# A change to a kernel

A Trainium2 kernel in raw Bass. Each change is traced through the code before it is run; then its result is given, and at the end why.

## The inputs

The reference program's inputs, by name, type and shape:

~~~text
x: float32 [16, 128, 256]
ctx_512: float32 [16, 128, 64]
L0_ffn_wg_router: float32 [32, 256]
L0_ffn_w_gate: float32 [32, 256, 176]
L0_ffn_w_up: float32 [32, 256, 176]
L0_ffn_w_down: float32 [32, 176, 256]
L0_ffn_ws_gate: float32 [256, 352]
L0_ffn_ws_up: float32 [256, 352]
L0_ffn_ws_down: float32 [352, 256]
~~~

## The kernel

This version passes the check below. Parts that the changes do not touch are left out, as marked.

~~~python
from contextlib import ExitStack
import numpy as np
import concourse.bass as bass
from concourse import mybir
F32 = mybir.dt.float32
BF16 = mybir.dt.bfloat16
U32 = mybir.dt.uint32
I32 = mybir.dt.int32
ALU = mybir.AluOpType
ACT = mybir.ActivationFunctionType
X = mybir.AxisListType.X
P = 128
B, S, D = 16, 128, 256
T = B * S
KV, G, DH = 8, 4, 8
HEADS = KV * G
NEXP, TOPK, FF = 32, 6, 176
CAP = 2 * (T * TOPK // NEXP)
CAP_BLOCKS = CAP // P
PARTS = 6
KROWS = PARTS * DH
KPAD = 64
VPAD = 32
KH = KV // 2
SCALE = float(1.0 / np.sqrt(np.float32(DH)))
LN_EPS = 1e-5
NSHARED = 2
NE2 = NEXP + NSHARED
SH_TILES = NSHARED * B
MOE_TILES = (T * TOPK) // P + NEXP
BLOCKS = (NEXP - 1) * CAP_BLOCKS + MOE_TILES
ROWS = BLOCKS * P
TRASH = ROWS
PADROWS = T + P
GU = 2 * FF
F0, F1 = P, FF - P
def build(nc, x, ctx, wrT, wgu, wdn0, wdn1, out):
    n2_d = nc.dram_tensor("n2_rows", (PADROWS, D), F32, kind="Internal").ap()
    acc_d = [nc.dram_tensor(f"acc{i}", (PADROWS, D), F32, kind="Internal").ap() for i in range(2)]
    n2T_d = nc.dram_tensor("n2_transposed", (B, P, 2, P), F32, kind="Internal").ap()
    tab_d = nc.dram_tensor("pair_table", (ROWS + TOPK * T, 2), F32, kind="Internal").ap()
    es = ExitStack()
    with es:
        def sb(name, shape, dt=F32):
            return es.enter_context(nc.sbuf_tensor(name, shape, dt))
        def sem(name):
            return es.enter_context(nc.semaphore(name))
# ... lines 48 to 54 left out
        before = sb("before", [P, P])
# ... lines 56 to 59 left out
        thr = sb("thr", [P, CAP_BLOCKS])
        xq = sb("xq", [P, 2, D])
        xr = sb("xr", [P, 2, D])
        cb = sb("cb", [P, 2, KV * DH])
        hT = sb("n1_rem_or_hT", [P, 2, D])
        n1, rem = [hT[:, i, :].rearrange("p (h d) -> p h d", d=DH) for i in range(2)]
        krem = sb("krem", [P, KV, DH])
        qs = sb("qs", [P, HEADS, KPAD], BF16)
        ks = sb("ks", [P, KV, KPAD], BF16)
        vx = sb("vx", [P, 2, KV, VPAD])
        OT = sb("OT", [P, G * S])
        arena = sb("qT_or_xg_yy", [P, 8, D])
        qT = arena[:, :, :].rearrange("p a d -> p (a d)").bitcast(BF16).rearrange(
            "p (u k s) -> p u k s", u=2, k=KV // 2)
        xg, yy = arena[:, 0:4, :], arena[:, 4:8, :]
        kT = sb("kT", [P, 2, KV, S], BF16)
        nm = sb("nm", [P, G, KV])
        mm = sb("mm", [P, G, P], BF16)
# ... lines 78 to 84 left out
        ve1 = sb("ve1", [P, 1])
        rs1 = sb("rs1", [P, 1])
        nb1 = sb("nb1", [P, 1])
        st2 = sb("st2", [P, 6])
        mv2 = sb("mv2", [P, 2])
        ve2 = sb("ve2", [P, 1])
        rs2 = sb("rs2", [P, 1])
        nb2 = sb("nb2", [P, 1])
        den = sb("den", [P, 2, KH, G, 1])
        hh = sb("at_n2T_or_h", [P, 2, D])
        at = hh[:, 0, :].rearrange("p (h d) -> p h d", d=DH)
# ... lines 96 to 139 left out
        FCH = 8
        wflat = wgu_s[:, :, :, :].rearrange("p e c f -> p (e c f)")
        fa, fb = [wflat[:, i * B * D:(i + 1) * B * D].rearrange("p (c a d) -> p c a d", c=FCH, d=D)
                  for i in range(2)]
        ps = es.enter_context(nc.psum_tensor("ps", [P, 8, 512], F32))
        psb = ps[:, :, :].bitcast(BF16)
        SM, SE, CQ, OB, DB = 0, 2, 4, 5, 7
        XB, LB, GB, HB, YB = 0, 1, 2, 4, 6
        names = """held const_pool const_sel const_dve init_iota init_and init_add init_zero init_done wr_in ws_in w_in nt_st
        kc0 kc1 kc2 kc3 ks_ready vx_ready stat1 mean1 veps1 rstd1 nb1_ready n1_ready qcopy0 qrem qcopy1 qs_ready
        q_tr k_tr m_tr q_ev k_ev m_ev s1 s2 pv rowmax mm_hi mm_ready expd
        o_ev o_tr den_ready o_free x2_ready stat2 mean2 veps2 rstd2 nb2_ready n2_ready n2_tr n2_ev lg lgmax pexp
        rz_ready sc_ready top_ready tix_ready s6_ready s6e_ready r6_ready w_ready ixf_ready
# ... lines 153 to 157 left out
        sig = {n: sem(n) for n in names}
# ... lines 159 to 166 left out
        y_st = [sem(f"y_st{i}") for i in range(4)]
        f_in = [sem(f"f_in{i}") for i in range(FCH)]
        f_st = sem("f_st")
        NCONST_POOL = 8
        block = es.enter_context(nc.Block())
        def due(n):
            return not isinstance(n, int) or n > 0
        def settle(eng):
            eng.sem_inc(sig["held"], 1)
        def steps(eng, step):
            for b in range(-3, 2):
                step(b, b // 2, b % 2)
            with eng.Fori(1, B // 2 - 2) as h:
                for u in range(2):
                    step(2 * h + u, h, u)
            for b in range(B - 4, B + 2):
                step(b, b // 2, b % 2)
        def has(b, off):
            return not isinstance(b, int) or 0 <= b + off < B
        AHEAD = 4
        def tiles(eng, tile, first=0):
            for shared, count in ((True, SH_TILES), (False, MOE_TILES)):
                for r in range(first if shared else 0, 8):
                    tile(r, 0, r, shared)
                with eng.Fori(1, count // 8 - 1) as m:
                    for r in range(8):
                        tile(8 * m + r, m, r, shared)
                for r in range(8):
                    tile(count - 8 + r, count // 8 - 1, r, shared)
        def later(i, m, r, shared, k):
            if isinstance(i, int):
                if shared and i + k >= SH_TILES:
                    i, shared = i + k - SH_TILES, False
                else:
                    i = i + k
                return (i, i // 8, i % 8, shared) if i < MOE_TILES else None
            return (i + k, m + (r + k) // 8, (r + k) % 8, shared)
        def nth(i, shared):
            return i + 1 if shared else i + 1 + SH_TILES
        @block.sync
        def _(sp):
            def load_x(b, u):
                sp.dma_start(xq[:, u, :], x[bass.ds(b, 1), :, :].rearrange("a p d -> p (a d)")).then_inc(xq_in[u], 16)
            def load_c(b, u):
                sp.dma_start(cb[:, u, :], ctx[bass.ds(b, 1), :, :].rearrange("a p d -> p (a d)")).then_inc(c_in[u], 16)
            def load_xT(s, w):
                sp.dma_start(xT[:, w, :].rearrange("p (c t) -> p c t", c=2),
                             n2T_d[bass.ds(s, 1), :, :, :].rearrange("a p c t -> p (a c) t")).then_inc(xs_in[w], 16)
            def load_r(b, u):
                sp.dma_start(xr[:, u, :], x[bass.ds(b, 1), :, :].rearrange("a p d -> p (a d)")).then_inc(xr_in[u], 16)
# ... lines 217 to 221 left out
            sp.wait_ge(sig["init_zero"], 1)
            sp.dma_start(acc_d[1][T:PADROWS, :], zero).then_inc(sig["init_done"], 16)
            sp.dma_start(acc_d[0][T:PADROWS, :], zero).then_inc(sig["init_done"], 16)
            sp.dma_start(n2_d[T:PADROWS, :], zero).then_inc(sig["init_done"], 16)
            sp.wait_ge(sig["init_add"], 2)
# ... lines 227 to 231 left out
            def step(b, h, u):
                o = 1 - u
                if has(b, -1):
                    if due(b):
                        sp.wait_ge(sig["x2_ready"], b)
                    sp.dma_start(acc_d[0][bass.ds((b - 1) * P, P), :], x2[:, :]).then_inc(x2_st, 16)
                if has(b, 1):
                    load_r(b + 1, o)
                if has(b, -1):
                    if due(b):
                        sp.wait_ge(sig["n2_ready"], b)
                    sp.dma_start(n2_d[bass.ds((b - 1) * P, P), :], n2[:, :]).then_inc(n2_st, 16)
                if has(b, 0):
                    e = 2 * b
                    sp.dma_start(wgu_s[:, bass.ds(e, 2), :, :], wgu[:, bass.ds(e, 2), :, :]).then_inc(sig["w_in"], 16)
                    sp.dma_start(wdn0_s[:, bass.ds(e, 2), :], wdn0[:, bass.ds(e, 2), :]).then_inc(sig["w_in"], 16)
                    sp.dma_start(wdn1_s[:, bass.ds(e, 2), :], wdn1[:, bass.ds(e, 2), :]).then_inc(sig["w_in"], 16)
                if has(b, 4) and has(b, 2):
                    sp.wait_ge(sig["n1_ready"], b + 3)
                    load_x(b + 4, u)
                if has(b, 3) and has(b, 1):
                    sp.wait_ge(sig["vx_ready"], b + 2)
                    load_c(b + 3, o)
                if has(b, -1):
                    sp.wait_ge(sig["n2_ev"], b)
                    sp.dma_start(n2T_d[bass.ds(b - 1, 1), :, :, :].rearrange("a p c t -> p (a c) t"), n2T).then_inc(sig["nt_st"], 16)
                if isinstance(b, int) and b == B - 1:
                    sp.wait_ge(sig["pv"], KV * B)
                    sp.wait_ge(sig["nt_st"], 16 * (B - 1))
                    load_xT(0, 0)
                    load_xT(1, 1)
            steps(sp, step)
            sp.wait_ge(sig["nt_st"], 16 * B)
            def sequence(s, i):
                if not isinstance(s, int) or s + 2 < B:
                    sp.wait_ge(sig["gu"], 2 * s + 2)
                    load_xT(s + 2, i % 2)
                sp.wait_ge(sig["y_ready"], s + 1)
                sp.dma_start(acc_d[1][bass.ds(s * P, P), :], yy[:, i, :]).then_inc(ys_st[i], 16)
            with sp.Fori(0, B // 4 - 1) as m:
                for i in range(4):
                    sequence(4 * m + i, i)
            for i in range(4):
                sequence(B - 4 + i, i)
            fv = [a[0:T, :].rearrange("(c a p) d -> c p a d", p=P, c=FCH) for a in acc_d]
            ov = out.rearrange("(c a) p d -> c p a d", c=FCH)
            for i in (0, 2):
                sp.wait_ge(y_st[i], 16 * (MOE_TILES // 4))
            for c in range(FCH):
                sp.dma_start(fa[:, c, :, :], fv[0][c]).then_inc(f_in[c], 16)
            for i in (1, 3):
                sp.wait_ge(y_st[i], 16 * (MOE_TILES // 4))
            for c in range(FCH):
                sp.dma_start(fb[:, c, :, :], fv[1][c]).then_inc(f_in[c], 16)
            for c in range(FCH):
                sp.wait_ge(sig["fin_add"], c + 1)
                sp.dma_start(ov[c], fa[:, c, :, :]).then_inc(f_st, 16)
            sp.wait_ge(f_st, 16 * FCH)
        @block.gpsimd
        def _(pool):
            g = nc.gpsimd
            cp = sig["const_pool"]
            g.memset(idf[:, :], 0.0).then_inc(cp, 1)
            g.memset(idb[:, :], 0.0).then_inc(cp, 1)
            g.memset(before[:, :], 1.0).then_inc(cp, 1)
            g.memset(vx[:, :, :, :], 0.0).then_inc(cp, 1)
            g.iota(initi, [[1, BLOCKS]], base=0, channel_multiplier=BLOCKS % P).then_inc(sig["init_iota"], 1)
            pool.wait_ge(cp, 4)
            for m in (idf, idb):
                g.affine_select(out=m[:, :], in_=m[:, :], compare_op=ALU.not_equal, fill=1.0, base=0,
                                pattern=[[-1, P]], channel_multiplier=1).then_inc(cp, 1)
            g.affine_select(out=before[:, :], in_=before[:, :], compare_op=ALU.is_gt, fill=0.0, base=0,
                            pattern=[[1, P]], channel_multiplier=-1).then_inc(cp, 1)
            g.iota(lane[:, :], [[1, NEXP]], base=0, channel_multiplier=0, allow_small_or_imprecise_dtypes=True)
            g.iota(jcol[:, :], [[1, 1]], base=0, channel_multiplier=1, allow_small_or_imprecise_dtypes=True)
            g.iota(thr[:, :], [[P, CAP_BLOCKS]], base=0, channel_multiplier=0, allow_small_or_imprecise_dtypes=True)
            g.iota(tok[:, :], [[1, 1]], base=0, channel_multiplier=1, allow_small_or_imprecise_dtypes=True)
            g.iota(trc[:, :], [[T, TOPK]], base=TRASH, channel_multiplier=1, allow_small_or_imprecise_dtypes=True)
            g.memset(neghalf[:, :], -0.5)
            g.memset(vx[:, :, :, DH:DH + 1], 1.0).then_inc(cp, 1)
            def selector():
                cs = sig["const_sel"]
                g.memset(kvsel[:, :, :], 1.0).then_inc(cs, 1)
                ksv = kvsel[:, :, :].rearrange("p (a b) c -> p a b c", b=2)
                pool.wait_ge(cs, 1)
                g.affine_select(out=ksv, in_=ksv, compare_op=ALU.is_ge, fill=0.0, base=0,
                                pattern=[[-2, KV // 2], [-KPAD, 2], [0, P]], channel_multiplier=1).then_inc(cs, 1)
                pool.wait_ge(cs, 2)
                g.affine_select(out=ksv, in_=ksv, compare_op=ALU.is_ge, fill=0.0, base=1,
                                pattern=[[2, KV // 2], [KPAD, 2], [0, P]], channel_multiplier=-1).then_inc(cs, 1)
            def scatter(c, u):
                pool.wait_ge(sig["slot_ready"], c + 1)
                pool.wait_ge(sig["ids_ready"], c + 1)
                if isinstance(c, int) and c == 0:
                    pool.wait_ge(sig["init_done"], 16 * 4)
                settle(pool)
                for k in range(TOPK):
                    g.indirect_dma_start(tab_d, bass.IndirectOffsetOnAxis(ap=slot[:, u, k:k + 1], axis=0),
                                         dat[:, u, k, :], None).then_inc(pair_st[u], 16)
            def scale_bias(mv, ve, rs, nb, s0, s1, s2, n):
                settle(pool)
                g.tensor_scalar(ve[:, :], mv[:, 1:2], LN_EPS, None, ALU.add).then_inc(s0, 1)
                pool.wait_ge(s0, n)
                g.tensor_tensor(rs[:, :], ve[:, :], neghalf[:, :], ALU.pow).then_inc(s1, 1)
                pool.wait_ge(s1, n)
                settle(pool)
                g.tensor_scalar(nb[:, :], mv[:, 0:1], rs[:, :], -1.0, ALU.mult, ALU.mult).then_inc(s2, 1)
            def step(b, h, u):
                o = 1 - u
                if has(b, -1):
                    pool.wait_ge(sig["mean2"], b)
                    if due(b - 1):
                        pool.wait_ge(sig["n2_ready"], b - 1)
                    scale_bias(mv2, ve2, rs2, nb2, sig["veps2"], sig["rstd2"], sig["nb2_ready"], b)
                if has(b, 2):
                    n = b + 2
                    pool.wait_ge(c_in[u], 16 * (h + 2))
                    if due(n):
                        pool.wait_ge(sig["k_tr"], n)
                    c3 = cb[:, u, :].rearrange("p (k d) -> p k d", d=DH)
# ... lines 352 to 365 left out
                if has(b, 1):
                    if due(KV * b):
                        pool.wait_ge(sig["pv"], KV * b)
                    settle(pool)
                    g.tensor_copy(vx[:, o, :, 0:DH], cb[:, o, :].rearrange("p (k d) -> p k d", d=DH)
                                  ).then_inc(sig["vx_ready"], 1)
                if has(b, 3):
                    pool.wait_ge(sig["mean1"], b + 4)
                    if due(b + 3):
                        pool.wait_ge(sig["n1_ready"], b + 3)
                    scale_bias(mv1, ve1, rs1, nb1, sig["veps1"], sig["rstd1"], sig["nb1_ready"], b + 4)
                if isinstance(b, int) and b == -2:
                    selector()
# ... lines 379 to 383 left out
            def gather(i, m, r):
                if r % 4 == 0:
                    pool.wait_ge(sig["ixg_ready"], 2 * m + r // 4 + 1)
                if not isinstance(i, int) or i >= 4:
                    pool.wait_ge(sig["x_tr"], i - 3)
                settle(pool)
                g.indirect_dma_start(xg[:, r % 4, :], None, n2_d,
                                     bass.IndirectOffsetOnAxis(ap=ixg[:, r // 4, r % 4:r % 4 + 1], axis=0)
                                     ).then_inc(g_in[r % 4], 16)
            def add(i, m, r):
                pool.wait_ge(sig["y_ready"], i + 1 + B)
                if r % 4 == 0:
                    pool.wait_ge(sig["ixa_ready"], 4 * m + 2 * (r // 4) + 2)
                if r >= 2:
                    pool.wait_ge(y_st[(r - 2) % 4], 32 * m + 16 * ((r - 2) // 4 + 1))
                elif not isinstance(m, int) or m > 0:
                    pool.wait_ge(y_st[r + 2], 32 * m)
                settle(pool)
                g.indirect_dma_start(acc_d[r % 2], bass.IndirectOffsetOnAxis(ap=ixa[:, r // 4, r % 4:r % 4 + 1], axis=0),
                                     yy[:, r % 4, :], None, compute_op=ALU.add).then_inc(y_st[r % 4], 16)
            pool.wait_ge(sig["blk_ready"], 1)
# ... lines 405 to 414 left out
            def tile(i, m, r):
                if not isinstance(i, int) or i + AHEAD < MOE_TILES:
                    gather(i + AHEAD, m + (r + AHEAD) // 8, (r + AHEAD) % 8)
                add(i, m, r)
            for r in range(8):
                tile(r, 0, r)
            with pool.Fori(1, MOE_TILES // 8 - 1) as m:
                for r in range(8):
                    tile(8 * m + r, m, r)
            for r in range(8):
                tile(MOE_TILES - 8 + r, MOE_TILES // 8 - 1, r)
        @block.scalar
        def _(act):
            a = nc.scalar
            def silu(i, m, r, shared):
                w, n = r % 2, nth(i, shared)
                act.wait_ge(sig["gu"], n)
                if not isinstance(n, int) or n > 2:
                    act.wait_ge(sig["h_ready"], n - 2)
                a.activation(sg[:, w, :], ps[:, GB + w, 0:FF], ACT.Silu).then_inc(sig["sg_ready"], 1)
            def step(b, h, u):
                o = 1 - u
                if has(b, 0):
                    act.wait_ge(sig["m_tr"], b + 1)
                    if due(KV * b):
                        act.wait_ge(sig["s2"], KV * b)
                    a.activation(mT[:, :], psb[:, DB, 0:G * S], ACT.Copy).then_inc(sig["m_ev"], 1)
                if has(b, -1):
                    act.wait_ge(sig["pv"], KV * b)
                    act.wait_ge(sig["o_tr"], 2 * b - 1)
                    a.activation(OT[:, :], ps[:, OB + 1, :], ACT.Copy).then_inc(sig["o_ev"], 1)
                for kv in range(KV):
                    if has(b, 0):
                        n = KV * b + kv
                        act.wait_ge(sig["s2"], n + 1)
                        if due(n - 1):
                            act.wait_ge(sig["pv"], n - 1)
                        a.activation(pr[:, kv % 2, :], ps[:, SE + kv % 2, :], ACT.Exp,
                                     scale=SCALE).then_inc(sig["expd"], 1)
                    if kv == 0 and has(b, 1):
                        act.wait_ge(sig["q_tr"], 2 * (b + 1) + 2)
                        a.activation(qT[:, o, 2:4, :], psb[:, CQ, :], ACT.Copy).then_inc(sig["q_ev"], 1)
                    if kv == 1 and has(b, 2):
                        act.wait_ge(sig["n1_ready"], b + 3)
                        a.activation(qs[:, :, 0:3 * DH].rearrange("p h (j d) -> p h j d", d=DH),
                                     n1.unsqueeze(2).broadcast_to([P, HEADS, 3, DH]),
                                     ACT.Copy).then_inc(sig["qcopy0"], 1)
                    if kv == 3 and has(b, 2):
                        act.wait_ge(sig["qrem"], b + 3)
                        a.activation(qs[:, :, 3 * DH:5 * DH].rearrange("p h (j d) -> p h j d", d=DH),
                                     rem.unsqueeze(2).broadcast_to([P, HEADS, 2, DH]),
                                     ACT.Copy).then_inc(sig["qcopy1"], 1)
                    if kv == 4 and has(b, -1):
                        act.wait_ge(sig["nb2_ready"], b)
                        if due(16 * (b - 1)):
                            act.wait_ge(n2_st, 16 * (b - 1))
                        a.activation(n2[:, :], x2[:, :], ACT.Identity, bias=nb2[:, :],
                                     scale=rs2[:, :]).then_inc(sig["n2_ready"], 1)
                    if kv == 5 and has(b, 0):
                        act.wait_ge(sig["pv"], KV * b + KH)
                        if due(2 * b):
                            act.wait_ge(sig["o_tr"], 2 * b)
                        a.activation(OT[:, :], ps[:, OB, :], ACT.Copy).then_inc(sig["o_ev"], 1)
                    if kv == 5 and has(b, 2):
                        act.wait_ge(sig["q_tr"], 2 * (b + 2) + 1)
                        if isinstance(b, int) and b == -2:
                            act.wait_ge(sig["init_done"], 16 * 4)
                        a.activation(qT[:, u, 0:2, :], psb[:, CQ, :], ACT.Copy).then_inc(sig["q_ev"], 1)
                    if kv == 5 and has(b, -1):
                        act.wait_ge(sig["n2_tr"], b)
                        if due(b - 1):
                            act.wait_ge(sig["lg"], b - 1)
                            act.wait_ge(sig["nt_st"], 16 * (b - 1))
                        a.activation(n2T[:, :, :], ps[:, DB, 0:D], ACT.Copy).then_inc(sig["n2_ev"], 1)
                    if kv == 6 and has(b, 3):
                        act.wait_ge(sig["nb1_ready"], b + 4)
                        if due(b + 3):
                            act.wait_ge(sig["qrem"], b + 3)
                        a.activation(n1[:, :, :].rearrange("p (g k) d -> p k g d", g=G),
                                     xq[:, o, :].rearrange("p (k g d) -> p k g d", k=KV, g=G), ACT.Identity,
                                     bias=nb1[:, :], scale=rs1[:, :]).then_inc(sig["n1_ready"], 1)
                    if kv == 6 and has(b, 2):
                        act.wait_ge(sig["k_tr"], b + 3)
                        a.activation(kT[0:KPAD, u, 0:KV:2, :], psb[0:KPAD, CQ, 0:KV // 2 * S].rearrange("p (k s) -> p k s", s=S),
                                     ACT.Copy)
                    if kv == 6 and has(b, -1):
                        act.wait_ge(sig["lgmax"], b)
                        a.activation(pe_[:, :], ps[:, DB, 0:NEXP], ACT.Exp, bias=nlm[:, :],
                                     accum_out=zs[:, :]).then_inc(sig["pexp"], 1)
                    if kv == 7 and has(b, 2):
                        a.activation(kT[KPAD:P, u, 1:KV:2, :], psb[KPAD:P, CQ, 0:KV // 2 * S].rearrange("p (k s) -> p k s", s=S),
                                     ACT.Copy).then_inc(sig["k_ev"], 1)
                    if kv == 6 and isinstance(b, int) and b == B:
                        silu(0, 0, 0, True)
            steps(act, step)
            def result(i, m, r, shared):
                if shared:
                    q = r // 2
                    act.wait_ge(sig["dn"], i + 1)
                    if not isinstance(m, int) or m > 0:
                        act.wait_ge(ys_st[q], 16 * m)
                    a.activation(yy[:, q, :], ps[:, YB + q % 2, 0:D], ACT.Copy).then_inc(sig["y_ready"], 1)
                    return
                act.wait_ge(sig["dn"], nth(i, shared))
                if r % 4 == 0:
                    act.wait_ge(sig["ixa_ready"], 4 * m + 2 * (r // 4) + 2)
                if not isinstance(i, int) or i >= 4:
                    act.wait_ge(y_st[r % 4], 32 * m + 16 * (r // 4))
                else:
                    act.wait_ge(ys_st[i], 16 * (B // 4))
                a.activation(yy[:, r % 4, :], ps[:, YB + r % 2, 0:D], ACT.Copy,
                             scale=wj[:, r // 4, r % 4:r % 4 + 1]).then_inc(sig["y_ready"], 1)
            def tile(i, m, r, shared):
                w, n = r % 2, nth(i, shared)
                act.wait_ge(sig["h_tr"], n)
                if not isinstance(n, int) or n > 2:
                    act.wait_ge(sig["dn"], n - 2)
                a.activation(hT[:, w, :], ps[:, HB + w, 0:D], ACT.Copy).then_inc(sig["hT_ready"], 1)
                nx = later(i, m, r, shared, 1)
                if nx:
                    silu(*nx)
                if not shared or r % 2 == 1:
                    result(i, m, r, shared)
            tiles(act, tile)
        @block.tensor
        def _(pe):
# ... lines 541 to 543 left out
            def q_transposes(b, half):
                for pr_ in range(2):
                    for g in range(G):
                        pair = 2 * half + pr_
                        h0 = g * KV + 2 * pair
                        last = t.transpose(psb[:, CQ, (pr_ * G + g) * S:(pr_ * G + g + 1) * S],
                                           qs[:, h0:h0 + 2, :].rearrange("p h k -> p (h k)"), idb[:, :])
                last.then_inc(sig["q_tr"], 1)
            def x_transpose(i, m, r):
                pe.wait_ge(g_in[r % 4], 32 * m + 16 * (r // 4 + 1))
                for c in range(2):
                    last = t.transpose(ps[:, XB, c * P:(c + 1) * P], xg[:, r % 4, c * P:(c + 1) * P], idf[:, :])
                last.then_inc(sig["x_tr"], 1)
            def expert_of(j):
                return nc.values_load(etab[0:1, bass.ds(j, 1)], engines=(mybir.EngineType.PE,), min_val=0, max_val=NE2 - 1,
                                      skip_runtime_bounds_check_because="a sum of 31 comparisons, or one of the shared halves")
            def gate_up(i, m, r, shared, e):
# ... lines 561 to 568 left out
                for c in range(2):
                    last = t.matmul(ps[:, GB + w, 0:GU], x[:, c * P:(c + 1) * P],
                                    wgu_s[:, bass.ds(e, 1), c, :].rearrange("p a f -> p (a f)"),
                                    start=(c == 0), stop=(c == 1))
                last.then_inc(sig["gu"], 1)
            def tile_list(i):
                if i == 1:
                    pe.wait_ge(sig["run_ready"], B)
                    t.matmul(ps[:, LB, 0:NEXP], ones[:, :], run[:, 0, :], start=True, stop=True).then_inc(sig["cnt"], 1)
                if i == 5:
                    pe.wait_ge(sig["ej_ready"], 1)
                    t.matmul(ps[0:1, LB, 0:P], ej[:, :], idf[:, :], start=True, stop=True).then_inc(sig["et_mm"], 1)
                if i == 24:
                    pe.wait_ge(sig["w_in"], 16 * 3 * (NEXP // 2))
                    pe.wait_ge(sig["et_ready"], 1)
                    pe.wait_ge(sig["g2_in"], 16)
                    for c in range(2):
                        last = t.transpose(ps[:, LB, c * P:(c + 1) * P], g2[:, :, c], idf[:, :])
                    last.then_inc(sig["idt_tr"], 1)
            def h_transpose(i, m, r, shared):
                w = r % 2
                if shared and isinstance(i, int) and i < 2:
                    pe.wait_ge(sig["h_pad"], i + 1)
                pe.wait_ge(sig["h_ready"], nth(i, shared))
                for c in range(2):
                    last = t.transpose(ps[:, HB + w, c * P:(c + 1) * P], hh[:, w, c * P:(c + 1) * P], idf[:, :])
                last.then_inc(sig["h_tr"], 1)
            def down(i, m, r, shared, e):
                w, n = r % 2, nth(i, shared)
                bank = YB + (r // 2 % 2 if shared else w)
                first, last_one = (w == 0, w == 1) if shared else (True, True)
                pe.wait_ge(sig["hT_ready"], n)
                if isinstance(n, int) and n == 3:
                    pe.wait_ge(sig["pp_ready"], B)
                t.matmul(ps[:, bank, 0:D], hT[:, w, 0:P],
                         wdn0_s[:, bass.ds(e, 1), :].rearrange("p a f -> p (a f)"), start=first, stop=False)
                t.matmul(ps[:, bank, 0:D], hT[0:F1, w, P:2 * P],
                             wdn1_s[:, bass.ds(e, 1), :].rearrange("p a f -> p (a f)"), start=False, stop=last_one).then_inc(sig["dn"], 1)
            expert = {}
            def tile(i, m, r, shared):
                if shared:
                    if isinstance(i, int):
                        tile_list(i)
                    expert[0] = NEXP + r % 2
                nx, nx2 = later(i, m, r, shared, 1), later(i, m, r, shared, 2)
                if nx:
                    expert[1] = NEXP + (r + 1) % 2 if nx[3] else expert_of(nx[0])
                if not shared and r == 0 and (not isinstance(i, int) or i > 0):
                    expert[0] = expert_of(i)
                h_transpose(i, m, r, shared)
                if nx:
                    gate_up(*nx, expert[1])
                if nx2 and not nx2[3]:
                    x_transpose(*nx2[:3])
                down(i, m, r, shared, expert[0])
                expert[0] = expert[1]
            def o_transposes(half):
                for g in range(G):
                    last = t.transpose(ps[:, OB + half, g * S:(g + 1) * S], OT[:, g * S:(g + 1) * S], idf[:, :])
                last.then_inc(sig["o_tr"], 1)
            def step(b, h, u):
                o = 1 - u
                if has(b, -1):
                    pv(b - 1, KV - 1, o)
                if isinstance(b, int) and b == B + 1:
                    tile(0, 0, 0, True)
                if has(b, 0):
                    pe.wait_ge(sig["mm_ready"], b + 1)
                    if due(b - 1):
                        pe.wait_ge(sig["pexp"], b - 1)
                    for g in range(G):
                        last = t.transpose(psb[:, DB, g * S:(g + 1) * S], mm[:, g, :], idb[:, :])
                    last.then_inc(sig["m_tr"], 1)
                for kv in range(KV):
                    pair = kv // 2
                    if has(b, 1):
                        n = KV * (b + 1) + kv
                        if due(n - 1):
                            pe.wait_ge(sig["rowmax"], n - 1)
                        if kv == 0:
                            pe.wait_ge(sig["k_ev"], b + 2)
                        if kv == KH:
                            pe.wait_ge(sig["q_ev"], 2 * (b + 1) + 2)
                        for g in range(G):
                            last = t.matmul(ps[:, SM + kv % 2, g * S:(g + 1) * S],
                                            qT[:, o, pair, g * S:(g + 1) * S], kT[:, o, kv, :], start=True, stop=True)
                        last.then_inc(sig["s1"], 1)
                    if has(b, 0):
                        n = KV * b + kv
                        if due(n - 1):
                            pe.wait_ge(sig["expd"], n - 1)
                        if kv == 0:
                            pe.wait_ge(sig["m_ev"], b + 1)
                            if isinstance(b, int) and b == 0:
                                pe.wait_ge(sig["const_sel"], 3)
                        t.matmul(ps[:, SE + kv % 2, :], kT[:, u, kv, :], qT[:, u, pair, :],
                                 start=True, stop=False)
                        t.matmul(ps[:, SE + kv % 2, :], kvsel[:, kv, :], mT[:, :],
                                 start=False, stop=True).then_inc(sig["s2"], 1)
                    if kv == 0 and has(b, 1):
                        q_transposes(b + 1, 1)
                    if kv == 0 and has(b, -1):
                        pe.wait_ge(sig["o_ev"], 2 * b)
                        o_transposes(1)
                    if kv == 2 and has(b, -2):
                        pe.wait_ge(sig["mk_ready"], b - 1)
                        if not has(b, 0):
                            pe.wait_ge(sig["pexp"], b - 1)
                        t.matmul(ps[:, DB, 0:NEXP], before[:, :], mk[:, :], start=True, stop=False)
                        t.matmul(ps[:, DB, 0:NEXP], ones[:, :], run[:, u, :],
                                 start=False, stop=True).then_inc(sig["pos"], 1)
                    if kv >= 1 and has(b, 0):
                        pv(b, kv - 1, u)
                    if kv == 5 and has(b, 2):
                        pe.wait_ge(sig["qs_ready"], b + 3)
                        if due(2 * (b + 2)):
                            pe.wait_ge(sig["q_ev"], 2 * (b + 2))
                        q_transposes(b + 2, 0)
                    if kv == 5 and has(b, -1):
                        pe.wait_ge(sig["n2_ready"], b)
                        if due(b - 1):
                            pe.wait_ge(sig["pp_ready"], b - 1)
                        for c in range(2):
                            last = t.transpose(ps[:, DB, c * P:(c + 1) * P], n2[:, c * P:(c + 1) * P], idf[:, :])
                        last.then_inc(sig["n2_tr"], 1)
                    if kv == 6 and has(b, 0):
                        pe.wait_ge(sig["o_ev"], 2 * b + 1)
                        o_transposes(0)
                    if kv == 6 and has(b, 2):
                        pe.wait_ge(sig["ks_ready"], b + 3)
                        pe.wait_ge(sig["q_ev"], 2 * (b + 2) + 1)
                        for pair in range(KV // 2):
                            last = t.transpose(psb[:, CQ, pair * S:(pair + 1) * S],
                                               ks[:, 2 * pair:2 * pair + 2, :].rearrange("p h k -> p (h k)"), idb[:, :])
                        last.then_inc(sig["k_tr"], 1)
                    if kv == 6 and isinstance(b, int) and b == B:
                        pe.wait_ge(sig["ws_in"], 16 * 3)
                        gate_up(0, 0, 0, True, NEXP)
                    if kv == 6 and has(b, -1):
                        pe.wait_ge(sig["n2_ev"], b)
                        if isinstance(b, int) and b == 1:
                            pe.wait_ge(sig["wr_in"], 16)
                        for c in range(2):
                            last = t.matmul(ps[:, DB, 0:NEXP], n2T[:, c, :], wr_s[:, c, :],
                                            start=(c == 0), stop=(c == 1))
                        last.then_inc(sig["lg"], 1)
            def pv(b, kv, u):
                half, p0 = kv // KH, VPAD * (kv % KH)
                pe.wait_ge(sig["expd"], KV * b + kv + 1)
                if kv % KH == 0:
                    if due(2 * b + half - 1):
                        pe.wait_ge(sig["o_free"], 2 * b + half - 1)
                    if kv == 0:
                        pe.wait_ge(sig["vx_ready"], b + 1)
                t.matmul(ps[p0:p0 + VPAD, OB + half, :], vx[:, u, kv, :], pr[:, kv % 2, :],
                         start=True, stop=True).then_inc(sig["pv"], 1)
            steps(pe, step)
            tiles(pe, tile, 1)
        @block.vector
        def _(dve):
# ... lines 729 to 733 left out
            v.memset(mm[:, :, :], 0.0)
            v.memset(kT[:, :, :, :], 0.0)
            v.memset(run[:, 0, :], 0.0).then_inc(sig["const_dve"], 1)
            v.memset(init[:, :, 1:2], 0.0).then_inc(sig["init_add"], 1)
# ... lines 738 to 742 left out
            def x_copy(i, m, r):
                w = r % 2
                dve.wait_ge(sig["x_tr"], i + 1)
                dve.wait_ge(sig["gu"], i - 1 + SH_TILES)
                v.tensor_copy(xT[:, w, :], ps[:, XB, 0:D]).then_inc(sig["xT_ready"], 1)
            def gated(i, m, r, shared):
                w, n = r % 2, nth(i, shared)
                dve.wait_ge(sig["sg_ready"], n)
                if not isinstance(n, int) or n > 2:
                    dve.wait_ge(sig["h_tr"], n - 2)
                v.tensor_tensor(hh[:, w, 0:FF], sg[:, w, :], ps[:, GB + w, FF:GU], ALU.mult).then_inc(sig["h_ready"], 1)
# ... lines 754 to 813 left out
            def step(b, h, u):
                o = 1 - u
                def rowmax(kv):
                    if has(b, 1):
                        n = KV * (b + 1) + kv
                        if due(n + 1):
                            dve.wait_ge(sig["s1"], n + 1)
                        if kv == 0:
                            if due(b + 1):
                                dve.wait_ge(sig["mm_ready"], b + 1)
                        v.tensor_reduce(nm[:, :, kv], ps[:, SM + kv % 2, :].rearrange("p (g t) -> p g t", g=G),
                                        X, ALU.max, negate=True).then_inc(sig["rowmax"], 1)
                def heads_of(half):
                    return ps[:, OB + half, :].rearrange("p (g k d) -> p k g d", g=G, k=KH)
                def recip(c, half):
                    dve.wait_ge(sig["o_tr"], 2 * c + half + 1)
                    v.reciprocal(den[:, half, :, :, :], heads_of(half)[:, :, :, DH:DH + 1]).then_inc(sig["den_ready"], 1)
                def quotient(c, half):
                    dve.wait_ge(sig["den_ready"], 2 * c + half + 1)
                    v.tensor_tensor(at[:, half * HEADS // 2:(half + 1) * HEADS // 2, :].rearrange("p (k g) d -> p k g d", g=G),
                                    heads_of(half)[:, :, :, 0:DH], den[:, half, :, :, :].broadcast_to([P, KH, G, DH]),
                                    ALU.mult).then_inc(sig["o_free"], 1)
                if isinstance(b, int) and b == 0:
                    dve.wait_ge(sig["const_pool"], NCONST_POOL)
                if isinstance(b, int) and b == B + 1:
                    v.memset(hh[:, 0, FF:D], 0.0).then_inc(sig["h_pad"], 1)
                    gated(0, 0, 0, True)
                    dve.wait_ge(sig["nt_st"], 16 * B)
                    v.memset(hh[:, 1, FF:D], 0.0).then_inc(sig["h_pad"], 1)
                rowmax(0)
                if has(b, -2):
                    c = b - 2
# ... lines 846 to 852 left out
                    v.tensor_scalar(s6e[:, :], s6[:, :], 1e-20, None, ALU.add).then_inc(sig["s6e_ready"], 1)
                rowmax(1)
                if has(b, -2):
                    dve.wait_ge(sig["oh_ready"], c + 1)
# ... lines 857 to 867 left out
                if has(b, -2):
                    dve.wait_ge(sig["r6_ready"], c + 1)
                    if due(16 * TOPK * (h - 1)):
                        dve.wait_ge(pair_st[u], 16 * TOPK * (h - 1))
                    v.tensor_scalar(dat[:, u, :, 1], top[:, 0:TOPK], r6[:, :], None,
                                    ALU.mult).then_inc(sig["w_ready"], 1)
                if has(b, -1):
                    dve.wait_ge(sig["o_free"], 2 * b)
                    dve.wait_ge(xr_in[o], 16 * (h + u))
                    if due(16 * (b - 1)):
                        dve.wait_ge(x2_st, 16 * (b - 1))
                        dve.wait_ge(sig["n2_ready"], b - 1)
                    v.tensor_tensor(x2[:, :], at[:, :, :].rearrange("p h d -> p (h d)"), xr[:, o, :],
                                    ALU.add).then_inc(sig["x2_ready"], 1)
                rowmax(2)
                if has(b, -1):
                    dve.wait_ge(sig["x2_ready"], b)
                    v.bn_stats(st2[:, :], x2[:, :]).then_inc(sig["stat2"], 1)
                if has(b, -2):
                    if due(c):
                        dve.wait_ge(sig["tok_ready"], c)
                    v.tensor_copy(dat[:, u, :, 0], tok[:, :].broadcast_to([P, TOPK])).then_inc(sig["ids_ready"], 1)
                if has(b, -1):
                    dve.wait_ge(sig["stat2"], b)
                    if due(b - 1):
                        dve.wait_ge(sig["nb2_ready"], b - 1)
                    settle(dve)
                    v.bn_aggr(mv2[:, :], st2[:, :]).then_inc(sig["mean2"], 1)
                if isinstance(b, int) and b == B + 1:
                    tile(0, 0, 0, True)
                if has(b, 2):
                    dve.wait_ge(sig["qcopy0"], b + 3)
                    if due(b + 2):
                        dve.wait_ge(sig["qs_ready"], b + 2)
                    v.tensor_tensor(rem[:, :, :], n1[:, :, :], qs[:, :, 0:DH], ALU.subtract).then_inc(sig["qrem"], 1)
                rowmax(3)
                if has(b, -2):
                    dve.wait_ge(sig["pos"], c + 1)
# ... lines 906 to 911 left out
                if has(b, 3):
                    dve.wait_ge(xq_in[o], 16 * (h + u + 2))
                    v.bn_stats(st1[:, :], xq[:, o, :]).then_inc(sig["stat1"], 1)
                rowmax(4)
                if has(b, -2):
                    dve.wait_ge(sig["pk_ready"], c + 1)
# ... lines 918 to 920 left out
                if has(b, 3):
                    dve.wait_ge(sig["stat1"], b + 4)
                    if due(b + 3):
                        dve.wait_ge(sig["nb1_ready"], b + 3)
                    settle(dve)
                    v.bn_aggr(mv1[:, :], st1[:, :]).then_inc(sig["mean1"], 1)
                if has(b, -2):
                    dve.wait_ge(sig["sl0_ready"], c + 1)
                    if due(c):
                        dve.wait_ge(sig["trc_ready"], c)
                    v.tensor_tensor(sl1[:, :], sl0[:, :], trc[:, :], ALU.subtract).then_inc(sig["sl1_ready"], 1)
# ... lines 932 to 935 left out
                if has(b, -2):
                    dve.wait_ge(sig["sl1_ready"], c + 1)
                    v.tensor_tensor(sl2[:, :], sl1[:, :], va[:, :], ALU.mult).then_inc(sig["sl2_ready"], 1)
                rowmax(5)
                if has(b, -2):
                    dve.wait_ge(sig["sl2_ready"], c + 1)
                    v.tensor_tensor(slot[:, u, :], sl2[:, :], trc[:, :], ALU.add).then_inc(sig["slot_ready"], 1)
                rowmax(6)
                if has(b, -2):
                    dve.wait_ge(sig["slot_ready"], c + 1)
                    v.tensor_scalar(trc[:, :], trc[:, :], float(P), None, ALU.add).then_inc(sig["trc_ready"], 1)
                if has(b, -1):
                    dve.wait_ge(sig["lg"], b)
                    v.tensor_reduce(nlm[:, :], ps[:, DB, 0:NEXP], X, ALU.max, negate=True).then_inc(sig["lgmax"], 1)
                rowmax(7)
                if has(b, -1):
                    dve.wait_ge(sig["pexp"], b)
                    v.reciprocal(rz[:, :], zs[:, :]).then_inc(sig["rz_ready"], 1)
                if has(b, 1):
                    dve.wait_ge(sig["rowmax"], KV * (b + 2))
                    if due(b + 1):
                        dve.wait_ge(sig["m_tr"], b + 1)
                    mp = mm[:, :, :].rearrange("p g (i r) -> p g i r", i=2)
# ... lines 959 to 985 left out
def kernel(x, ctx_512, L0_ffn_wg_router, L0_ffn_w_gate, L0_ffn_w_up, L0_ffn_w_down,
# ... lines 987 to 989 left out
    def rows(w):
        return w.reshape(w.shape[0], w.shape[1] // P, P, w.shape[2]).transpose(2, 0, 1, 3)
# ... lines 992 to 1005 left out
    args = {n: nc.dram_tensor(n, v.shape, mybir.dt.from_np(v.dtype), kind="ExternalInput").ap() for n, v in arrays.items()}
    out = nc.dram_tensor("out", (B, S, D), F32, kind="ExternalOutput").ap()
# ... lines 1008 to 1011 left out
~~~

## The check

Each version is built for the chip and then run in the instruction-level simulator with its race detector on. The run must end, and the outputs must be finite and agree with the reference within bounds. A version can fail by a data race, a semaphore race, a deadlock, NaN or inf, wrong values, a read of memory that it has not written, or a refusal by the build. The simulator fills memory that was never written with NaN and refuses most reads of bytes that still belong to an earlier tile.

## Change 1, to the kernel above

~~~diff
--- before.py
+++ after.py
@@ -273,8 +273,8 @@
                     sequence(4 * m + i, i)
             for i in range(4):
                 sequence(B - 4 + i, i)
-            fv = [a[0:T, :].rearrange("(c a p) d -> c p a d", p=P, c=FCH) for a in acc_d]
-            ov = out.rearrange("(c a) p d -> c p a d", c=FCH)
+            fv = [a[0:T, :].rearrange("(c p a) d -> c p a d", p=P, c=FCH) for a in acc_d]
+            ov = out.rearrange("b s d -> (b s) d").rearrange("(c p a) d -> c p a d", p=P, c=FCH)
             for i in (0, 2):
                 sp.wait_ge(y_st[i], 16 * (MOE_TILES // 4))
             for c in range(FCH):
@@ -454,6 +454,13 @@
                     if kv == 0 and has(b, 1):
                         act.wait_ge(sig["q_tr"], 2 * (b + 1) + 2)
                         a.activation(qT[:, o, 2:4, :], psb[:, CQ, :], ACT.Copy).then_inc(sig["q_ev"], 1)
+                    if kv == 0 and has(b, 2):
+                        act.wait_ge(sig["nb1_ready"], b + 3)
+                        if due(b + 2):
+                            act.wait_ge(sig["qrem"], b + 2)
+                        a.activation(n1[:, :, :].rearrange("p (g k) d -> p k g d", g=G),
+                                     xq[:, u, :].rearrange("p (k g d) -> p k g d", k=KV, g=G), ACT.Identity,
+                                     bias=nb1[:, :], scale=rs1[:, :]).then_inc(sig["n1_ready"], 1)
                     if kv == 1 and has(b, 2):
                         act.wait_ge(sig["n1_ready"], b + 3)
                         a.activation(qs[:, :, 0:3 * DH].rearrange("p h (j d) -> p h j d", d=DH),
@@ -486,13 +493,6 @@
                             act.wait_ge(sig["lg"], b - 1)
                             act.wait_ge(sig["nt_st"], 16 * (b - 1))
                         a.activation(n2T[:, :, :], ps[:, DB, 0:D], ACT.Copy).then_inc(sig["n2_ev"], 1)
-                    if kv == 6 and has(b, 3):
-                        act.wait_ge(sig["nb1_ready"], b + 4)
-                        if due(b + 3):
-                            act.wait_ge(sig["qrem"], b + 3)
-                        a.activation(n1[:, :, :].rearrange("p (g k) d -> p k g d", g=G),
-                                     xq[:, o, :].rearrange("p (k g d) -> p k g d", k=KV, g=G), ACT.Identity,
-                                     bias=nb1[:, :], scale=rs1[:, :]).then_inc(sig["n1_ready"], 1)
                     if kv == 6 and has(b, 2):
                         act.wait_ge(sig["k_tr"], b + 3)
                         a.activation(kT[0:KPAD, u, 0:KV:2, :], psb[0:KPAD, CQ, 0:KV // 2 * S].rearrange("p (k s) -> p k s", s=S),
@@ -622,6 +622,18 @@
                     x_transpose(*nx2[:3])
                 down(i, m, r, shared, expert[0])
                 expert[0] = expert[1]
+            def key_scores(b, kv, o):
+                n = KV * b + kv
+                if due(n - 1):
+                    pe.wait_ge(sig["rowmax"], n - 1)
+                if kv == 0:
+                    pe.wait_ge(sig["k_ev"], b + 1)
+                if kv == KH:
+                    pe.wait_ge(sig["q_ev"], 2 * b + 2)
+                for g in range(G):
+                    last = t.matmul(ps[:, SM + kv % 2, g * S:(g + 1) * S], qT[:, o, kv // 2, g * S:(g + 1) * S],
+                                    kT[:, o, kv, :], start=True, stop=True)
+                last.then_inc(sig["s1"], 1)
             def o_transposes(half):
                 for g in range(G):
                     last = t.transpose(ps[:, OB + half, g * S:(g + 1) * S], OT[:, g * S:(g + 1) * S], idf[:, :])
@@ -641,18 +653,10 @@
                     last.then_inc(sig["m_tr"], 1)
                 for kv in range(KV):
                     pair = kv // 2
-                    if has(b, 1):
-                        n = KV * (b + 1) + kv
-                        if due(n - 1):
-                            pe.wait_ge(sig["rowmax"], n - 1)
-                        if kv == 0:
-                            pe.wait_ge(sig["k_ev"], b + 2)
-                        if kv == KH:
-                            pe.wait_ge(sig["q_ev"], 2 * (b + 1) + 2)
-                        for g in range(G):
-                            last = t.matmul(ps[:, SM + kv % 2, g * S:(g + 1) * S],
-                                            qT[:, o, pair, g * S:(g + 1) * S], kT[:, o, kv, :], start=True, stop=True)
-                        last.then_inc(sig["s1"], 1)
+                    if kv == 0 and has(b, 1):
+                        key_scores(b + 1, 0, o)
+                    if kv + 1 < KV and has(b, 1):
+                        key_scores(b + 1, kv + 1, o)
                     if has(b, 0):
                         n = KV * b + kv
                         if due(n - 1):
~~~

### Trace

1. The hunks, in order.
   - Hunk 1, sync: `fv` and `ov` are regrouped from `(c a p)` to `(c p a)`. `out` is flattened first. Touches `acc_d`, `fa`, `fb`, `out`.
   - Hunk 2, scalar: the `n1` activation appears at `kv == 0`, `has(b, 2)`, reading `xq[:, u, :]`, waiting `nb1_ready` b+3 and `qrem` b+2, incrementing `n1_ready`.
   - Hunk 3, scalar: the old copy at `kv == 6`, `has(b, 3)`, slot `o`, goes with its two waits.
   - Hunk 4, tensor: new `key_scores(b, kv, o)` on banks SM+kv%2, `rowmax`, `k_ev`, `q_ev`, `s1`.
   - Hunk 5, tensor: the inline block goes. Scores 0 and 1 are issued at kv 0, then score kv+1 at each kv up to 6.

2. Hunk 1, shapes. T = 2048, c = 8, p = 128, so a = 2. Row = 256c + 2p + a for both accumulators. `out` is (16,128,256), flat row 128b+s, and `ov[c]` uses the same formula. `fa[:, c, :, :]` is [128, 2, 256], matching each side. Old row: 256c + 128a + p. Both cover rows 256c to 256c+255 for chunk c, so the `y_st` and `fin_add` waits guard the same bytes. The fin_add code is among the left-out lines, but source, other source and destination share one permutation, so an elementwise sum by chunk is unaffected. In DRAM partition p now covers 512 contiguous elements, inside the tensors.

3. Hunk 2, counts. Old: at step b, batch b+3, `n1_ready` becomes b+4. New: at step b, batch b+2, it becomes b+3.
   - b=-3: `has(-3, 2)` is false, nothing.
   - b=-2: batch 0, `nb1_ready` 1, no qrem wait since due(0) is false, slot u=0.
   - b=5: batch 7, `nb1_ready` 8, `qrem` 7, slot u=1, which is 7%2.
   - b=13: batch 15, `nb1_ready` 16; b=14 none. Sixteen increments in all.
   
   Does qcopy0 at kv 1 still see its batch? It waits `n1_ready` b+3, just incremented by its neighbour.

4. Can `n1` be overwritten too early? Its readers are qcopy0 (scalar) and `rem = n1 - qs` (vector), which itself waits `qcopy0`. `qrem` ≥ b+2 means batch b+1's subtraction is complete, and that followed its qcopy0. Closed. Removing the kv 6 copy removes a `qrem` b+3 wait, but kv 3 waits the same value for qcopy1.

5. Can `xq[u]`, `rs1` or `nb1` be replaced while read? SP waits `n1_ready` b+3 before `load_x(b + 4, u)`: batch b+2 is read by then. Pool waits `n1_ready` b+3 before `scale_bias` for batch b+3, hence after batch b+2's activation. The fill of xq reaches scalar through `xq_in`, `stat1`, `mean1`, `nb1_ready`, whatever the step.

6. Does the later `n1` close a cycle? Act step b kv 0 needs `nb1_ready` b+3 from pool step b-1. Its printed waits there are `mean2` b-1, `k_tr` b+1 (PE step b-2), `pv` 8(b-1) (PE start of step b-1), `mean1` b+3 (vector step b-1) and `n1_ready` b+2 (act step b-1 kv 0). The vector's `bn_aggr` at b-1 waits `nb1_ready` b+2, from pool step b-2. Everything points backwards.
   First trips: pool -3 gives `nb1_ready` 1; act -2 gives `n1_ready` 1; pool -2 and SP -2 proceed. At b=-1, act waits `q_tr` 2 first; PE -1 gives it after `k_ev` 1, from act -2 kv 7. SP -1 then loads x batch 3, which the vector wants at step 0. Pool's `selector()` at -2 sits behind `n1_ready` 1, which needs no selector. Parts of pool's step are left out and are not guessed at.

7. SP in a middle trip: it already waits `n2_ready` b, produced at act step b kv 4, before reaching the `n1_ready` b+3 wait, now met at kv 0. For b=0 it needs act step 0 kv 0, which depends on `mm_ready` 1 and on loads already issued. No circular wait shows.

8. Hunk 4, bank reuse. Score n writes bank n%2, last read by rowmax of n-2. The wait is `rowmax` ≥ n-1, which covers scores 0 to n-2. For b=-1: n=0 and n=1 wait nothing, banks 0 and 1 are fresh; n=2 waits 1. For b=0: n=8 waits 7, n=9 waits 8, n=15 waits 14. A score being written and the rowmax still open sit in different banks, so the PSUM page's collision rule of the Trainium skill is respected. Scores are issued 0 to 7 in order, so the vector's `s1` ≥ n+1 still names score n.

9. Are the operands ready for the earlier score? `k_ev` b'+1 with b'=b+1 equals the old b+2. `q_ev` 2b'+2 equals the old 2(b+1)+2. Score 4 now falls in loop kv 3, reading qT pair 2, which act writes at kv 0 after `q_tr` 2(b+1)+2. PE issued `q_transposes(b + 1, 1)` at loop kv 0, so it is already on the queue. Pairs 0 and 1 were evacuated before `k_ev` on scalar. CQ stays protected since score 0 still waits `k_ev` before q_transposes at kv 0.

10. Overwrites of kT and qT: score reads at step b use slot `o`; act writes slot `u` for batch b+2 at kv 5 to 7, and writes `qT[o, 2:4]` at kv 0 before score 4. Slot `u`'s readers in step b are the s2 matmuls: even heads after s2 of kv 6, odd heads after s2 of kv 7, qT pairs 0 and 1 after kv 5. These are unchanged.

11. Does the tighter rowmax wait deadlock? At loop kv, PE now needs the vector's rowmax(kv-1) before issuing s2(kv). The vector's sections must not need PE work at or after that point.
   - kv 1 needs rowmax(0): first in the vector step.
   - kv 2 needs rowmax(1): the printed waits are router work of batch b-2.
   - kv 3 needs rowmax(2): `o_free` 2b rests on o_transposes(1) at PE kv 0; `x2_st`, `n2_ready` b-1 are older.
   - kv 4 needs rowmax(3): `qcopy0` b+3 is act kv 1, needing s2 of kv 0 and 1, the q_tr at kv 0 and `nb1_ready` b+3. PE has issued the s2 and q_tr work; `nb1_ready` b+3 comes from pool step b-1.
   - kv 5 needs rowmax(4): `pos` comes from PE kv 2, `mk_ready` from before.
   - kv 6 needs rowmax(5): the printed section needs `nb1_ready` b+3, from pool step b-1. PE itself waits `qs_ready` b+3 at kv 5, so that must come without kv 6 anyway.
   
   At kv 7 no score is issued, so `lg` and `lgmax`, which come from PE kv 6, stay outside. At kv 0 the second wait, `rowmax` 8(b+1), is implied by `mm_ready` b+1 where batch b exists, since mm follows `rowmax` 8(b+1) at the end of vector step b-1. Lines 846 to 852, 857 to 867, 906 to 911, 918 to 920 and 932 to 935 are left out.

12. Ends and names: step 14 issues scores of batch 15; step 15 has none. XB and LB reuse comes after. `pair` remains defined for s2; `key_scores` precedes `step`. Operand kinds are unchanged.

13. Forecast: nothing printed fails. The riskiest new access is score kv+1 into SM+(kv+1)%2, closed by `pe.wait_ge(sig["rowmax"], n - 1)`. The remaining doubt is a deadlock through unprinted vector or pool waits. A pass is expected.

Verdict before the run: it passes the check (chance of passing: 88 in 100).

### Result

The version passed the check.

## Why change 1 passed

A near version deadlocked:

~~~text
DeadlockException: Deadlock detected!
simulate(): machine quiescent with 30 timeline(s) still parked — deadlock:
  core 0 I-1274: parked on SemWait { wait: SyncWait { sync_type: semaphore, id: 126, ant_name: Some("qrem"), wait_mode: sem_ge_imm, wait_value: Some(2), wait_reg: None }, receive_overhead_ns: 8 }
  core 0 I-2301: parked on SemWait { wait: SyncWait { sync_type: semaphore, id: 138, ant_name: Some("rowmax"), wait_mode: sem_ge_imm, wait_value: Some(4), wait_reg: None }, receive_overhead_ns: 29 }
[cut]
~~~

From that version to this one:

~~~diff
--- before.py
+++ after.py
@@ -458,5 +458,5 @@
                         act.wait_ge(sig["nb1_ready"], b + 3)
                         if due(b + 2):
-                            act.wait_ge(sig["qrem"], b + 3)
+                            act.wait_ge(sig["qrem"], b + 2)
                         a.activation(n1[:, :, :].rearrange("p (g k) d -> p k g d", g=G),
                                      xq[:, u, :].rearrange("p (k g d) -> p k g d", k=KV, g=G), ACT.Identity,
~~~

The place most easily broken is the threshold on the moved `n1` activation. At step b it writes batch b+2, so it must wait only for the subtraction of batch b+1: `act.wait_ge(sig["qrem"], b + 2)`. That count shows the previous readers of `n1` are finished. The wait `nb1_ready` b+3 covers the new scale and bias.

The near version waited `qrem` b+3, the subtraction of the same batch. That needs `qcopy0` b+3, which the scalar engine issues at kv 1, behind the activation: a cycle. `due(b + 2)` skips the wait at b=-2, so it first bites at b=-1 with value 2, matching the message's `qrem` 2.

The park on `rowmax` 4 is likely the tensor engine in `key_scores` with n=5, issued in loop kv 4. `rowmax(3)` stands behind the vector's wait on `qcopy0` 2. The message does not name the engines.

The rule, from the code and confirmed by the message, is that a wait must not require a count that its own queue enables only later. With b+2, the count comes from vector step b-1. The early score into the other SM bank stays guarded by `pe.wait_ge(sig["rowmax"], n - 1)`.

The trace in hindsight. The forecast was right. Step 4 decided it: `qrem` b+2 means batch b+1's subtraction is complete. Step 6, the cycle test, follows `nb1_ready` but not this `qrem` wait, whose count comes from vector step b-1.

Step 6, "Its printed waits there are": the list is incomplete. Pool step b-1 also waits `c_in` and `n2_ready` b-2, both met by earlier steps. Step 11, "`lg` and `lgmax`, which come from PE kv 6": only `lg` does; `lgmax` is incremented by the vector's `tensor_reduce`. Step 11, "the printed waits are router work of batch b-2": no wait is printed between `rowmax(0)` and `rowmax(1)`, only the `s6e` instruction; the `oh_ready` wait stands after `rowmax(1)`. Its kv 5 item also leaves out the vector's `xq_in[o]` wait, whose load SP issues in step b-1.

Steps 2, 6 and 11 rested partly on left-out lines. The pass settles in the simulator the doubt of step 13 about unprinted vector or pool waits; on a chip it is not run.

To carry over. When a producer moves to a later step in a software pipeline, recompute each wait for the batch it now writes. Check that the reuse wait on a single buffer such as `n1` names the previous batch's reader, not a reader that depends on this same write.
